# A change to a kernel

A Trainium2 kernel in raw Bass. Each change is traced through the code before it is run; then its result is given, and at the end why.

## The inputs

The reference program's inputs, by name, type and shape:

~~~text
x: float32 [1250, 512]
src: int32 [20000]
dst: int32 [20000]
edge_type_2: int32 [20000]
edge_type_8: int32 [20000]
edge_weight: float32 [20000]
L0_gnn_W: float32 [512, 1024]
L0_gnn_b: float32 [512]
L1_gnn_W: float32 [512, 512]
L1_gnn_a_src: float32 [8, 64]
L1_gnn_a_dst: float32 [8, 64]
L1_gnn_et_emb: float32 [8, 8]
L1_gnn_ln_gamma: float32 [512]
L1_gnn_ln_beta: float32 [512]
L2_gnn_W_self: float32 [512, 512]
L2_gnn_W_neigh: float32 [512, 512]
L2_gnn_bias: float32 [512]
L2_gnn_gamma: float32 [512]
L2_gnn_beta: float32 [512]
L3_gnn_basis1: float32 [30, 512, 512]
L3_gnn_att1: float32 [2, 30]
L3_gnn_gate_w1: float32 [2, 512, 1]
L3_gnn_root1: float32 [512, 512]
L3_gnn_bias1: float32 [512]
L3_gnn_basis2: float32 [30, 512, 512]
L3_gnn_att2: float32 [2, 30]
L3_gnn_gate_w2: float32 [2, 512, 1]
L3_gnn_root2: float32 [512, 512]
L3_gnn_bias2: float32 [512]
~~~

## The kernel

This version passes the check below. Parts that the changes do not touch are left out, as marked.

~~~python
import concourse.bass as bass
from concourse import mybir
from contextlib import ExitStack
import numpy as np
F32, BF16, I32 = mybir.dt.float32, mybir.dt.bfloat16, mybir.dt.int32
F32R, F16 = mybir.dt.float32r, mybir.dt.float16
ALU, ACT, AX = mybir.AluOpType, mybir.ActivationFunctionType, mybir.AxisListType
P = 128
N, E, D = 1250, 20000, 512
NB = -(-N // P)
NP = NB * P
EP, T = 125, 160
GT = 16
LB = 4
HI, LO = NP >> LB, 1 << LB
KO = HI + LO
PAIRS = E // 256 + NB
SLOTS = 2 * PAIRS
REL = 2
BUCKETS = REL * NB
SRC_PAIRS = -(-((E + BUCKETS * (P - 1)) // P + NB) // 16) * 8
# ... lines 22 to 27 stand in the diff
        nc.clear_and_free_semaphores(taken)
        nc.all_engine_barrier(sem_only=True)
    ctx.callback(give_back)
    def sem(what):
        taken.append(nc.alloc_semaphore(name=f"{name}_{what}_{nc.next_id()}"))
        return taken[-1]
    return sem
def chain(eng, sem):
    count = [0]
    def link(ins):
        count[0] += 1
        ins.then_inc(sem, 1)
        eng.wait_ge(sem, count[0])
    return link
def wait(eng, sem, value):
    if isinstance(value, int) and value <= 0:
        return
    eng.wait_ge(sem, value)
def peeled(eng, n, body, first=1, last=0):
    for i in range(first):
        body(i)
    with eng.Fori(first, n - last) as i:
        body(i)
    for i in range(n - last, n):
        body(i)
def is_first(i):
    return isinstance(i, int) and i == 0
def lagged(eng, steps, width, works, last=0):
    most = max(lag for lag, _ in works)
    def step(i):
        for u in range(width):
            for lag, work in works:
                back = -((u - lag) // width)
                if not (isinstance(i, int) and i < back):
                    work(i - back, u - lag + back * width)
    peeled(eng, steps, step, first=1 + most // width, last=last)
    for n in range(most):
        for lag, work in works:
            if n < lag:
                at = steps * width + n - lag
                work(at // width, at % width)
def constants():
    m = np.arange(HI)
    hb = P // LO
    c = {}
    c["ident"] = np.eye(P)
    e = np.arange(P)
    c["earlier"] = (e[None, :] < e[:, None]) * 1.0
# ... lines 76 to 81 stand in the diff
    c["head_of_feature"] = (feature // DH == np.arange(H)[None, None, :]).reshape(P, -1) * 1.0
    def on_his(a):
        return np.concatenate([a, np.zeros((P - HI, a.shape[1]))])
    same = m[:, None] // hb == m[None, :] // hb
    c["same_block"] = on_his(same * 1.0)
    c["lower_in_block"] = on_his((same & (m[:, None] < m[None, :])) * 1.0)
    c["first_of_lower_block"] = on_his(((m[:, None] % hb == 0) & (m[:, None] // hb < m[None, :] // hb)) * 1.0)
    c["block_head"] = on_his(np.tile(((m % hb == 0) & (m > 0))[:, None] * 1.0, (1, P)))
    cols, at = [], {}
    n = 0
    for k, v in c.items():
        at[k] = (n, n + v.shape[1])
        n += v.shape[1]
        cols.append(v)
    return np.concatenate(cols, 1).astype(np.float32), at
CONSTS, CAT = constants()
class Const:
    def __init__(self, tile):
        self.t = tile
# ... lines 101 to 170 stand in the diff
        ki = sb("key_int", [EP, T], I32)
        ti = sb("int_tmp", [EP, T], I32)
        hif = sb("hi_f", [EP, T], F32)
        lof = sb("lo_f", [EP, T], F32)
        onehot = sb("onehot", [EP, T, KO], BF16)
        onehotT = sb("onehotT", [KO, T, EP], BF16)
        cnt = sb("cnt", [HI, LO, T], F32)
        inc = sb("inc", [HI, LO, T], F32)
        pre = sb("prefix_parts", [HI, 2, LO, T], BF16)
        rankin = sb("rank_in_tile", [EP, T], F32)
        rankto = sb("rank_to_tile", [EP, T], F32)
# ... lines 182 to 186 left out
        with ExitStack() as c1:
# ... lines 188 to 193 left out
            transposed, counted, moved = sem("transposed"), sem("counted"), sem("moved")
# ... lines 195 to 223 left out
            def _(pe):
                def turn(g, _):
                    pe.wait_ge(onehots_ready, g * 2 + 2)
                    wait(pe, moved, g * 3)
# ... lines 228 to 239 left out
                def compare(g, _):
                    pe.wait_ge(moved, g * 3 + 2)
# ... lines 242 to 250 left out
            def _(act):
                with act.Fori(0, G) as g:
                    for w in range(2):
                        act.wait_ge(transposed, g * 2 + (w + 1))
                        nc.scalar.copy(
                            onehotT[:, bass.ds(g * GT + w * 8, 8), :], pt[:, w, :, 0:EP]).then_inc(moved, 1)
                    act.wait_ge(counted, g + 1)
                    nc.scalar.copy(cnt[:, :, bass.ds(g * GT, GT)].rearrange("p l t -> p t l"),
                                   pc[:, :, :]).then_inc(moved, 1)
        with ExitStack() as c1:
            sem = stage_semaphores(nc, c1, name)
            ps = c1.enter_context(nc.psum_tensor(f"{name}_pS", [HI, 4], F32))
# ... lines 263 to 270 left out
            def _(v):
# ... lines 272 to 296 left out
                with v.Fori(0, T // GT // 2) as g:
                    for w in range(2):
                        v.wait_ge(gathered, g * 2 + (w + 1))
                        nc.vector.tensor_tensor(
                            tmp[:, :, :, :], pg[:, w, :, :, :],
                            onehot[:, bass.ds(g * 2 * GT + w * GT, GT), HI:KO].unsqueeze(2).to_broadcast([EP, GT, 2, LO]),
                            ALU.mult).then_inc(taken, 1)
# ... lines 304 to 319 left out
            def _(pe):
# ... lines 321 to 332 left out
                def step(g):
                    for w in range(2):
                        wait(pe, taken, g * 2 + (w - 1))
                        for u in range(GT):
                            t = g * 2 * GT + (w * GT + u)
                            oh = onehotT[0:HI, bass.ds(t, 1), :].rearrange("p a n -> p (a n)")
                            ins = nc.tensor.matmul(
                                pg[:, w, u, :, :].rearrange("p n l -> p (n l)"), oh,
                                pre[:, :, :, bass.ds(t, 1)].rearrange("p n l a -> p (n l a)"), start=True, stop=True)
                        ins.then_inc(gathered, 1)
                peeled(pe, T // GT // 2, step)
def bucket_edges(nc, name, C, key, rel, packed, pair_block, tile_bucket, tile_bank, bucket_end, pos_p, pos_s, value):
    with ExitStack() as ctx:
        sb = lambda n, s, d: ctx.enter_context(nc.sbuf_tensor(f"{name}_{n}", s, d))
        sem = stage_semaphores(nc, ctx, name)
# ... lines 348 to 350 left out
        before = sb("before", [EP, BUCKETS, T], F32)
# ... lines 352 to 368 left out
        def _(v):
# ... lines 370 to 415 left out
            link(nc.vector.tensor_tensor(
                atleast[:, :, :], C.f("pair_start", 1).unsqueeze(1).to_broadcast([1, NB - 1, SRC_PAIRS]),
                start[0:1, 1:NB, 0].unsqueeze(2).to_broadcast([1, NB - 1, SRC_PAIRS]), ALU.is_ge))
            link(nc.vector.tensor_reduce(block_of[:, :], atleast[:, :, :].rearrange("p b j -> p j b"), AX.X, ALU.add))
            nc.vector.tensor_copy(pair_block, block_of[:, :])
            link(nc.vector.tensor_scalar(first_tile[:, :], starts[0:1, :], 1.0 / P, None, ALU.mult))
            nc.vector.tensor_copy(bucket_end[:, 0:BUCKETS - 1], first_tile[:, 1:BUCKETS])
            nc.vector.memset(bucket_end[:, BUCKETS - 1:BUCKETS], SRC_SLOTS)
            link(nc.vector.tensor_tensor(
                tile_after[:, :, :], C.f("iota_slot", 1).unsqueeze(1).to_broadcast([1, BUCKETS - 1, SRC_SLOTS]),
                first_tile[:, 1:BUCKETS].unsqueeze(2).to_broadcast([1, BUCKETS - 1, SRC_SLOTS]), ALU.is_ge))
# ... lines 427 to 429 left out
            link(nc.vector.tensor_scalar(tile_bucket, bucket_of[:, :], 1.0, None, ALU.add))
        @block.tensor
        def _(pe):
            pe.wait_ge(counted, 1)
            nc.tensor.matmul(pC[0:EP, 0, :], C.f("earlier", EP)[:, 0:EP], count[:, :], start=True, stop=True)
            nc.tensor.matmul(pC[:, 1, :], ones[:, :], count[:, :], start=True, stop=True,
# ... lines 436 to 442 stand in the diff
        ons = c1.enter_context(nc.sbuf_tensor(f"{name}_onehot_s", [EP, RING, 2, slots], F32))
        po = c1.enter_context(nc.psum_tensor(f"{name}_pO", [P, 2, D], F32))
        built, placed = sem("built"), sem("placed")
        if basis:
            basis.begin(c1, sem)
        block = c1.enter_context(nc.Block())
        if basis:
            @block.sync
            def _(sp):
                basis.load(sp)
            @block.scalar
            def _(act):
                basis.store(act)
        @block.vector
        def _(v):
# ... lines 458 to 463 stand in the diff
                    wait(v, placed, i * STEP + (u + 1 - RING))
                    nc.vector.tensor_scalar(onp[:, k, :], C.f("iota_p", EP), pos_p[:, bass.ds(t, 1)], None,
                                            ALU.is_equal)
                    if extra is not None:
                        nc.vector.tensor_scalar(ons[:, k, 1, :], C.f("iota_slot", EP)[:, 0:slots], pos_s[:, bass.ds(t, 1)],
                                                extra[:, bass.ds(t, 1)], ALU.is_equal, ALU.mult)
                    nc.vector.tensor_scalar(ons[:, k, 0, :], C.f("iota_slot", EP)[:, 0:slots], pos_s[:, bass.ds(t, 1)],
                                            value[:, bass.ds(t, 1)], ALU.is_equal, ALU.mult).then_inc(built, 1)
            peeled(v, T // STEP, step)
            v.wait_ge(placed, T)
            for n in values:
                nc.vector.tensor_copy(sorted_out[n], po[:, n, 0:slots])
        @block.tensor
        def _(pe):
            def step(i, first=False, last=False):
                for u in range(STEP):
                    pe.wait_ge(built, i * STEP + (u + 1))
                    for n in values:
# ... lines 482 to 495 stand in the diff
NSTEP = PAIRS // BODYP
def attention_pass(nc, name, C, table, idx, loc, pair_block, acc, weight, side):
    ns = H + 1
    with ExitStack() as ctx:
        sb = lambda n, s, d: ctx.enter_context(nc.sbuf_tensor(f"{name}_{n}", s, d))
        ps = lambda n, s, d: ctx.enter_context(nc.psum_tensor(f"{name}_{n}", s, d))
        sem = stage_semaphores(nc, ctx, name)
        rows = sb("rows", [P, BODYP, 2, D], F32)
        ohr = sb("onehot_ring", [P, 4, 2, P], F32)
        pS, pN = ps("pS", [P, 4, D], F32), ps("pN", [P, 4, D], F32)
        got = [sem(f"got{q}") for q in range(BODYP)]
        zeroed, built, weighted = sem("zeroed"), sem("onehot_built"), sem("weighted")
# ... lines 508 to 518 left out
        def _(v):
            nc.vector.memset(acc[:, :, :], 0.0).then_inc(zeroed, 1)
            nc.vector.memset(side[:, :, :], 0.0).then_inc(zeroed, 1)
            v.wait_ge(zeroed, 2)
            def build(i, u):
                wait(v, summed, i * BODYP + (u - 3))
                nc.vector.tensor_tensor(
                    ohr[:, u % 4, :, :], C.f("iota_p").unsqueeze(1).to_broadcast([P, 2, P]),
                    loc[:, bass.ds(i * 16 + u * 2, 2)].unsqueeze(2).to_broadcast([P, 2, P]),
                    ALU.is_equal).then_inc(built, 1)
            def multiply(i, u):
                v.wait_ge(got[u], (i + 1) * 32)
                r = rows[:, u, :, :].rearrange("p s (h d) -> p s h d", h=H)
                nc.vector.tensor_tensor(
                    r, r, weight[:, bass.ds(i * 16 + u * 2, 2), 0:H].unsqueeze(3).to_broadcast([P, 2, H, DH]),
                    ALU.mult).then_inc(weighted, 1)
# ... lines 535 to 546 left out
        def _(pe):
            def scatter(i, u):
                j = i * BODYP + u
                pe.wait_ge(built, j + 1)
# ... lines 551 to 563 left out
def count_edges(nc, name, C, loc, dst, tile_bucket, tile_bank, bucket_end, counts):
    RING, U = 4, 8
    with ExitStack() as ctx:
        sb = lambda n, s, d: ctx.enter_context(nc.sbuf_tensor(f"{name}_{n}", s, d))
        sem = stage_semaphores(nc, ctx, name)
# ... lines 569 to 573 left out
        iota_ready, zeroed, built, done, taken, emptied = (
            sem("iota_ready"), sem("zeroed"), sem("built"), sem("done"), sem("taken"), sem("emptied"))
        block = ctx.enter_context(nc.Block())
        @block.vector
        def _(v):
            nc.vector.memset(zero[:, :], 0.0).then_inc(zeroed, 1)
# ... lines 580 to 584 left out
            def build(i, u):
                t = i * U + u
                wait(v, done, t + 2 - RING)
                nc.vector.tensor_scalar(ohs[:, u % RING, :], iota_lo[:, :], loc[:, bass.ds(t, 1)], None, ALU.is_equal)
                nc.vector.tensor_scalar(ohd[:, u % RING, :], iota[:, :], dst[:, bass.ds(t, 1)], None, ALU.is_equal
                                        ).then_inc(built, 1)
            lagged(v, SRC_SLOTS // U, U, [(0, build)])
        @block.tensor
        def _(pe):
            pe.sem_inc(done, 1)
            def step(i):
                group = bass.ds(i * U, U)
                _, turn = nc.values_load_multi_w_load_instructions(
                    tile_bucket[0:1, group], (mybir.EngineType.PE,), min_val=1, max_val=BUCKETS,
                    skip_runtime_bounds_check_because="a sum of as many comparisons")
                _, bank = nc.values_load_multi_w_load_instructions(
                    tile_bank[0:1, group], (mybir.EngineType.PE,), min_val=0, max_val=1,
                    skip_runtime_bounds_check_because="a single bit")
                for u in range(U):
                    pe.wait_ge(emptied, turn[u] & 31)
                    pe.wait_ge(built, i * U + (u + 1))
                    for a, b in CH:
                        ins = nc.tensor.matmul(flat(pA[:, bass.ds(bank[u], 1), a:b]), ohs[:, u % RING, :],
                                               ohd[:, u % RING, a:b], start=False, stop=True, skip_group_check=True)
                    ins.then_inc(done, 1)
            peeled(pe, SRC_SLOTS // U, step)
        @block.scalar
        def _(act):
# ... lines 613 to 616 left out
            act.wait_ge(zeroed, 1)
# ... lines 618 to 628 left out
def store_counts(nc, name, ident, counts, both, by_target):
    with ExitStack() as ctx:
        sb = lambda n, s, d: ctx.enter_context(nc.sbuf_tensor(f"{name}_{n}", s, d))
        sem = stage_semaphores(nc, ctx, name)
# ... lines 633 to 635 left out
        added, laid, moved, moved_last = sem("added"), sem("laid"), sem("moved"), sem("moved_last")
        stored = [sem(f"stored{k}") for k in range(2)]
        block = ctx.enter_context(nc.Block())
        @block.tensor
        def _(pe):
            for k in range(BUCKETS):
                wait(pe, moved, k - 1)
# ... lines 643 to 648 left out
        def _(act):
            for k in range(BUCKETS):
                b, r = k // REL, k % REL
                if r == 0:
                    wait(act, stored[b % 2], b // 2 * 32)
                act.wait_ge(laid, k + 1)
                nc.scalar.copy(turned[:, b % 2, r, 0:2 * D], pT[:, k % 2, 0:2, :].rearrange("p a n -> p (a n)")
                               ).then_inc(moved, 1)
        @block.vector
        def _(v):
            for k in range(BUCKETS):
                b, r = k // REL, k % REL
                if r == 0:
                    wait(v, stored[b % 2], b // 2 * 32)
# ... lines 663 to 665 left out
                nc.vector.tensor_copy(turned[:, b % 2, r, 2 * D:NP], pT[:, k % 2, 2, 0:NP - 2 * D]).then_inc(moved_last, 1)
        @block.sync
        def _(sp):
            for b in range(NB):
                rows = slice(b * P, (b + 1) * P)
                sp.wait_ge(added, b + 1)
                sp.dma_start(both[rows, :], total[:, b % 2, :].bitcast(F32)).then_inc(stored[b % 2], 16)
                sp.wait_ge(moved, (b + 1) * REL)
                sp.wait_ge(moved_last, (b + 1) * REL)
                sp.dma_start(by_target[rows, :], turned[:, b % 2, :, :].rearrange("p r n -> p (r n)").bitcast(F32)
                             ).then_inc(stored[b % 2], 16)
            for k in range(2):
                sp.wait_ge(stored[k], NB // 2 * 32)
def edge_convolution(nc, name, C, identb, p_parts, q_table, idx, loc, pair_block, acc):
    RING, FR = BODYP, mybir.dt.float32r
    with ExitStack() as ctx:
        sb = lambda n, s, d: ctx.enter_context(nc.sbuf_tensor(f"{name}_{n}", s, d))
        ps = lambda n, s, d: ctx.enter_context(nc.psum_tensor(f"{name}_{n}", s, d))
        sem = stage_semaphores(nc, ctx, name)
        rows = sb("rows", [P, RING, 2, D], F32)
# ... lines 686 to 691 left out
        got = [sem(f"got{q}") for q in range(RING)]
        built, turned, turned_out, widened = (
# ... lines 694 to 697 left out
        def _(pool):
            for j in range(SRC_PAIRS):
                q = j % RING
                wait(pool, summed, j + 1 - RING)
# ... lines 702 to 705 left out
        def _(v):
            def build(i, u):
# ... lines 708 to 710 left out
                nc.vector.tensor_tensor(
                    ohb[:, u % 4, :, :], C.f("iota_p").unsqueeze(1).to_broadcast([P, 2, P]),
                    loc[:, bass.ds(i * 16 + u * 2, 2)].unsqueeze(2).to_broadcast([P, 2, P]),
                    ALU.is_equal).then_inc(built, 1)
# ... lines 715 to 728 left out
        def _(act):
            def evacuate(i, u):
# ... lines 731 to 733 left out
                nc.scalar.copy(ohT[:, u % 2, :, :], pT[:, u % 2, 0:2, :]).then_inc(turned_out, 1)
                wait(act, summed, j + (1 - RING))
                nc.scalar.copy(ohf[:, u, :, :], ohb[:, u % 4, :, :]).then_inc(widened, 1)
            def relu(i, u):
                act.wait_ge(summand, i * BODYP + (u + 1))
                nc.scalar.activation(rows[:, u, :, :], rows[:, u, :, :], ACT.Relu).then_inc(relued, 1)
            lagged(act, SRC_PAIRS // BODYP, BODYP, [(0, evacuate), (2, relu)])
        @block.tensor
        def _(pe):
            def turn(i, u):
                j = i * BODYP + u
                pe.wait_ge(built, j + 1)
# ... lines 746 to 770 left out
class BlockChain:
    def __init__(self, eng, sem, waited):
        self.eng, self.sem, self.waited, self.length = eng, sem, waited, None
# ... lines 774 to 779 left out
    def __call__(self, ins):
        self.count += 1
        ins.then_inc(self.sem, 1)
        self.eng.wait_ge(self.sem, self.base + self.count)
    def take_wait(self):
        self.eng.sem_inc(self.waited, 1)
class Normal:
    def __init__(self, nc, ctx, sem, name, per_block):
        sb = lambda n, w: ctx.enter_context(nc.sbuf_tensor(f"{name}_{n}", [P, w], F32))
# ... lines 789 to 806 left out
def node_stage(nc, name, X, ident, prepare, n_stats, weights, save, targets, narrow=None,
               keep_xT=None, ahead=None):
    nw = len(weights)
    with ExitStack() as ctx:
        sb = lambda n, s, d: ctx.enter_context(nc.sbuf_tensor(f"{name}_{n}", s, d))
        sem = stage_semaphores(nc, ctx, name)
# ... lines 813 to 819 left out
        py = ctx.enter_context(nc.psum_tensor(f"{name}_pY", [P, 2, nw, D], F32))
# ... lines 821 to 826 left out
        stored = [sem(f"stored{k}") for k in range(2)]
# ... lines 828 to 833 left out
        def two_behind(eng, first, second):
            def step(i):
                for k in range(2):
                    first(i * 2 + k, k)
                    if not is_first(i):
                        second(i * 2 + (k - 2), k, i - 1)
# ... lines 840 to 871 left out
        if ahead:
            @block.gpsimd
            def _(pool):
                def step(i):
                    for k in range(2):
                        b = i * 2 + k
                        wait(pool, normed, b - 1)
                        pool.sem_inc(s_pool, 1)
                        ahead[1](b, k).then_inc(went_ahead, 1)
# ... lines 881 to 883 left out
        def _(pe):
# ... lines 885 to 890 left out
            def multiply(b, k):
                pe.wait_ge(xcopied, b + 1)
                if n_dve:
                    wait(pe, dve_out, b - 1)
                wait(pe, act_out, b - 1)
                for w in range(nw):
                    for c in range(4):
                        ins = nc.tensor.matmul(py[:, k, w, :], xt[:, k, c, :], weights[w][0][:, c, :],
                                               start=c == 0, stop=c == 3)
                if narrow:
                    wait(pe, gated, b)
                    for c in range(4):
                        ins = nc.tensor.matmul(pn[:, k, :], xt[:, k, c, :], narrow[0][:, c, :],
                                               start=c == 0, stop=c == 3)
                ins.then_inc(multiplied, 1)
            def step(i):
                for k in range(2):
                    turn(i * 2 + k, k)
                    if k or not is_first(i):
                        multiply(i * 2 + (k - 1), 1 - k)
# ... lines 911 to 913 left out
        def _(act):
            def copy_x(b, k):
# ... lines 916 to 919 left out
                nc.scalar.copy(xt[:, k, :, :], pt[:, :, :]).then_inc(xcopied, 1)
                if save:
                    nc.scalar.copy(flat(X[:, bass.ds(b, 1), :]), xn[:, k, :]).then_inc(saved, 1)
            def finish(b, k, rounds):
# ... lines 924 to 931 left out
                if on_act:
                    wait(act, stored[k], rounds * (16 * len(tabled)))
# ... lines 934 to 938 left out
            def step(i):
                for k in range(2):
                    normal.roots(act, i * 2 + k)
                    if not is_first(i):
                        finish(i * 2 + (k - 2), k, i - 1)
                    copy_x(i * 2 + k, k)
# ... lines 945 to 948 left out
        def _(sp):
            with sp.Fori(0, NB // 2) as i:
                for k in range(2):
                    b = i * 2 + k
                    rows = sp.snap(b * P)
# ... lines 954 to 956 left out
                    for w in tabled:
                        sp.dma_start(targets[w][bass.ds(rows, P), :], yr[:, k, w, :]).then_inc(stored[k], 16)
            for k in range(2):
                sp.wait_ge(stored[k], NB // 2 * 16 * len(tabled))
class Normal3:
    def __init__(self, nc, ctx, sem, name, n_stats):
        sb = lambda n, w: ctx.enter_context(nc.sbuf_tensor(f"{name}_{n}", [P, NB, n_stats, w], F32))
# ... lines 964 to 989 left out
class Banks:
# ... lines 991 to 996 left out
    def at(self, g):
# ... lines 998 to 1000 left out
class Projection:
    def __init__(self, nc, stage, ident, banks, pt, xt, gates, sems, rows, split, own):
        self.nc, self.base, self.ident, self.banks, self.pt, self.xt, self.gates = nc, stage * NB, ident, banks, pt, xt, gates
        self.turned, self.copied, self.multiplied, self.gated, self.high_out = sems
        self.rows, self.split, self.own = rows, split, own
        self.nw = len(split) + 1
        self.first = banks.reserve(NB * self.nw)
# ... lines 1008 to 1014 left out
    def copy(self, act, b):
        at = self.base + b
        act.wait_ge(self.turned, at + 1)
        wait(act, self.multiplied, at - 1)
        self.nc.scalar.copy(self.xt[:, b % 2, :, :], self.pt[:, :, :]).then_inc(self.copied, 1)
    def multiply(self, pe, b):
        pe.wait_ge(self.copied, self.base + b + 1)
        for w, weights in enumerate([s[0] for s in self.split] + [self.own[0]]):
            g = self.first + b * self.nw + w
            self.banks.wait_free(pe, g)
            for c in range(4):
                ins = self.nc.tensor.matmul(self.banks.at(g), self.xt[:, b % 2, c, :], weights[:, c, :],
                                            start=c == 0, stop=c == 3)
        ins.then_inc(self.multiplied, 1)
# ... lines 1029 to 1045 left out
class Aggregation:
    def __init__(self, nc, stage, relations, banks, number, sems, count_rows, parts):
        self.nc, self.base, self.relations, self.banks, self.number = nc, stage * NB, relations, banks, number
        self.loaded, self.summed = sems
        self.count_rows, self.parts = count_rows, parts
        self.first = banks.reserve(NB)
    def load(self, sp, b):
        wait(sp, self.summed, self.base + b - 1)
        sp.dma_start(self.number[:, b % 2, 0:self.relations * NB, :].bitcast(F32), self.count_rows(b)
                     ).then_inc(self.loaded[b % 2], 16)
    def sum(self, pe, b, source):
        K = self.relations * NB
        pe.wait_ge(self.loaded[b % 2], ((self.base + b) // 2 + 1) * 16)
        self.banks.wait_free(pe, self.first + b)
# ... lines 1060 to 1068 left out
def dense_layers(nc, name, C, X, acc, side, V, W, part, gate_rows, product, edges_to, edges_from,
# ... lines 1070 to 1072 left out
    with ExitStack() as ctx:
        sb = lambda n, s, d: ctx.enter_context(nc.sbuf_tensor(f"{name}_{n}", s, d))
        sem = stage_semaphores(nc, ctx, name)
# ... lines 1076 to 1080 left out
        banks = Banks(ctx.enter_context(nc.psum_tensor(f"{name}_pY", [P, Banks.COUNT, D], F32)), sem("emptied"))
# ... lines 1082 to 1086 left out
        loaded, summed = [sem(f"loaded{k}") for k in range(2)], sem("summed")
        fetched, stored = sem("fetched"), sem("stored")
# ... lines 1089 to 1107 left out
        def _(sp):
# ... lines 1109 to 1123 left out
            for b in range(NB):
                sp.wait_ge(finished, 2 * NB + b + 1)
                n = min(P, N - b * P)
                sp.dma_start(out[b * P:b * P + n, :], held[0:n, b, :]).then_inc(stored, 16)
            sp.wait_ge(stored, 16 * NB)
# ... lines 1129 to 1280 left out
class TurnWeights:
    def __init__(self, nc, name, ident, pairs):
        self.nc, self.name, self.ident, self.pairs = nc, name, ident, pairs
    def begin(self, ctx, sem):
# ... lines 1285 to 1287 left out
        self.loaded = [sem(f"weights_loaded{k}") for k in range(2)]
        self.turned, self.copied = sem("weights_turned"), sem("weights_copied")
    def load(self, sp):
        for m, (w, _) in enumerate(self.pairs):
            wait(sp, self.turned, (m - 1) * 4)
            sp.dma_start(self.raw[:, m % 2, :, :], w.rearrange("(c p) i -> p c i", p=P)).then_inc(self.loaded[m % 2], 16)
    def turn(self, pe):
        for m in range(len(self.pairs)):
            pe.wait_ge(self.loaded[m % 2], (m // 2 + 1) * 16)
# ... lines 1297 to 1303 left out
    def copy(self, act):
        for m, (_, out) in enumerate(self.pairs):
            for ic in range(4):
                g = m * 4 + ic
                act.wait_ge(self.turned, g + 1)
                self.nc.scalar.copy(out[:, ic, :], self.pt[:, g % 2, :, :].rearrange("p o n -> p (o n)")
                                    ).then_inc(self.copied, 1)
GS = 4
# ... lines 1312 to 1317 left out
def edge_scores(nc, name, C, identb, est, edt, src_lo, src_block, loc, pair_block, es_out, ed_out,
                emb, types, weight, factor):
    U = 4
    STEPS = SLOTS // GS // U
    with ExitStack() as ctx:
        sb = lambda n, s, d: ctx.enter_context(nc.sbuf_tensor(f"{name}_{n}", s, d))
        ps = lambda n, s, d: ctx.enter_context(nc.psum_tensor(f"{name}_{n}", s, d))
        sem = stage_semaphores(nc, ctx, name)
# ... lines 1326 to 1339 left out
        built, turned, copied, looked = sem("built"), sem("turned"), sem("copied"), sem("looked")
# ... lines 1341 to 1361 left out
        def _(v):
# ... lines 1363 to 1366 left out
            def build(i, u):
                wait(v, turned, i * U + (u - 1))
                s = bass.ds((i * U + u) * GS, GS)
                for n, col in ((0, src_lo), (1, loc)):
                    nc.vector.tensor_tensor(oh[:, u % 2, n, :, :],
                                            C.f("iota_p").unsqueeze(1).to_broadcast([P, GS, P]),
                                            col[:, s].unsqueeze(2).to_broadcast([P, GS, P]),
                                            ALU.is_equal).then_inc(built, 1)
                wait(v, masked, i * U + (u - U + 1))
                nc.vector.tensor_tensor(ohb[:, u, :, :],
                                        C.f("iota_p")[:, 0:NB].unsqueeze(1).to_broadcast([P, GS, NB]),
                                        src_block[:, s].unsqueeze(2).to_broadcast([P, GS, NB]),
                                        ALU.is_equal).then_inc(built, 1)
            def mask(i, u):
                g = i * U + u
                v.wait_ge(built, g * 3 + 3)
# ... lines 1383 to 1386 left out
                nc.vector.tensor_tensor(
                    mine[:, u % 2, :, :, :],
                    pl[:, u % 2, 0:ES].rearrange("p (s b h) -> p s h b", h=H, b=NB),
                    ohb[:, u, :, :].unsqueeze(2).to_broadcast([P, GS, H, NB]), ALU.mult).then_inc(masked, 1)
# ... lines 1391 to 1395 left out
            def step(i):
                for u in range(U):
                    build(i, u)
                    for lag, work in ((2, mask), (3, take)):
                        if u >= lag:
                            work(i, u - lag)
                        elif not isinstance(i, int):
                            work(i - 1, U + u - lag)
# ... lines 1404 to 1410 left out
        def _(act):
            def step(i):
                for u in range(U):
                    g = i * U + u
                    act.wait_ge(turned, g + 1)
                    wait(act, looked, g - 1)
                    nc.scalar.copy(ohT[:, u % 2, :, :, :], pT[:, u % 2, :, :, :]).then_inc(copied, 1)
            peeled(act, STEPS, step)
        @block.tensor
        def _(pe):
            pe.wait_ge(tables, 1)
            def turn(i, u):
                g = i * U + u
                pe.wait_ge(built, g * 3 + 2)
# ... lines 1425 to 1444 left out
            def step(i):
                for u in range(U):
                    turn(i, u)
                    if u:
                        look(i, u - 1)
                    elif not isinstance(i, int):
                        look(i - 1, U - 1)
# ... lines 1452 to 1454 left out
L = SLOTS // PAIRS * P
def attention_weights(nc, name, C, es, ed, factor, loc, block_f, wt, turner):
    with ExitStack() as ctx:
        sb = lambda n, s, d: ctx.enter_context(nc.sbuf_tensor(f"{name}_{n}", s, d))
# ... lines 1459 to 1461 left out
        first = sb("e_and_carried", [PAIRS, H, L], F32)
# ... lines 1463 to 1476 left out
        sem = stage_semaphores(nc, ctx, name)
# ... lines 1478 to 1506 left out
        def _(v):
# ... lines 1508 to 1516 left out
            nc.vector.tensor_tensor(scored[:, :, 0:H], es[:, :, :], factor[:, :, :], ALU.mult).then_inc(scored_ready, 1)
# ... lines 1518 to 1562 left out
        def _(pe):
            turner.turn(pe)
            pe.wait_ge(scored_ready, 1)
            for c in range(EC):
                by_pair = scored[:, :, c].rearrange("p (j q) -> p q j", q=2)
                for q in range(2):
                    at = c % 2 * L + q * P
# ... lines 1570 to 1581 left out
            for h in range(H):
                for q in range(2):
                    at = (h % 2 * 2 + q) * PAIRS
                    ins = nc.tensor.transpose(pT[:, h // 2, at:at + PAIRS], t1[:, h, q * P:(q + 1) * P],
# ... lines 1586 to 1591 left out
    link(nc.vector.tensor_single_scalar(itmp[:, 1, :], v, 255, ALU.bitwise_and))
    link(nc.vector.tensor_scalar(loc[:, :], itmp[:, 1, :], 1.0, None, ALU.subtract))
    for out, shift, mask in outs:
        link(nc.vector.tensor_scalar(itmp[:, 1, :], v, shift, mask, ALU.logical_shift_right, ALU.bitwise_and))
        link(nc.vector.tensor_copy(out, itmp[:, 1, :]))
def gnn(nc, ins, consts, out):
    dram = lambda n, s: nc.dram_tensor(n, s, F32, kind="Internal").ap()
# ... lines 1599 to 1605 stand in the diff
        keep = lambda n, s, d: top.enter_context(nc.sbuf_tensor(n, s, d))
        C = Const(keep("const_table", [P, CONSTS.shape[1]], F32))
        identb = keep("identb", [P, P], BF16)
        ends = ("src", "dst")
        n_pairs = {"src": SRC_PAIRS, "dst": PAIRS}
        pairs = {k: keep(f"pair_block_{k}", [1, n_pairs[k]], I32) for k in ends}
        block_of_pair = keep("block_of_pair", [P, PAIRS], F32)
# ... lines 1613 to 1616 left out
        basis = [Basis(nc, f"basis{l}", ins[f"L3_gnn_basis{l + 1}"], ins[f"L3_gnn_att{l + 1}"], tab[f"w{l + 1}"])
                 for l in range(2)]
        with ExitStack() as ctx:
            sb = lambda n, s, d: ctx.enter_context(nc.sbuf_tensor(n, s, d))
            raw = sb("edge_ints", [EP, 4, T], I32)
            fld = sb("edge_fields", [EP, 6, T], F32)
            SRC, DST, T2, T8, WT, REL1 = range(6)
            with ExitStack() as c1:
# ... lines 1625 to 1628 left out
                def _(sp):
                    for n, k in enumerate(("src", "dst", "edge_type_2", "edge_type_8")):
                        sp.dma_start(raw[:, n, :], ins[k].rearrange("(p t) -> p t", t=T)).then_inc(edges_in, 16)
                    sp.dma_start(fld[:, WT, :], ins["edge_weight"].rearrange("(p t) -> p t", t=T)).then_inc(edges_in, 16)
# ... lines 1633 to 1648 left out
            bucket_edges(nc, "src", C, f(SRC), f(REL1), [(f(DST), 1 << SH1)], pairs["src"][:, :], tile_bucket[:, :],
                         tile_bank[:, :], bucket_end[:, :], pos_p, pos_s, value)
# ... lines 1651 to 1654 left out
            with ExitStack() as c1:
                counts = c1.enter_context(nc.sbuf_tensor("counts", [P, NB, REL, NP], F32))
                dst = c1.enter_context(nc.sbuf_tensor("dst_of_src", [P, SRC_SLOTS], F32))
# ... lines 1658 to 1671 left out
        W = [keep(f"weights{n}", [P, 4, D], F32) for n in range(3)]
# ... lines 1673 to 1676 left out
        with ExitStack() as ctx:
# ... lines 1678 to 1721 left out
            def _(v):
# ... lines 1723 to 1727 left out
                nc.vector.tensor_tensor(
                    a_heads[:, :, :, :],
                    C.f("head_of_feature").rearrange("p (c h) -> p c h", c=4).unsqueeze(2).to_broadcast([P, 4, 2, H]),
                    a_in[:, :, :].unsqueeze(3).to_broadcast([P, 4, 2, H]), ALU.mult).then_inc(a_spread, 1)
# ... lines 1732 to 1739 left out
        with ExitStack() as ctx:
            p_parts = [ctx.enter_context(nc.sbuf_tensor(f"p_{n}", [P, NB, D], mybir.dt.float32r))
                       for n in ("high", "low")]
            node_stage(nc, "n0", X, C.f("ident"), take_x, 0,
                       [(W[0], "bias_split", (V["L0_gnn_b"], p_parts)), (W[1], "table", None)], False,
                       [None, tab["q"]])
            edge_convolution(nc, "e0", C, identb, p_parts, tab["q"], idx["q"], loc["src"], pairs["src"], acc)
# ... lines 1747 to 1751 left out
        node_stage(nc, "n1", X, C.f("ident"), norm_of_sum, 1, [(W[2], "table", None)], True, [tab["h"]],
                   narrow=(score_w, (est, edt)))
        with ExitStack() as ctx:
            es, ed, factor = (ctx.enter_context(nc.sbuf_tensor(f"edge_{n}", [P, SLOTS, H], F32))
                              for n in ("e_src", "e_dst", "factor"))
            edge_scores(nc, "scores", C, identb, est, edt, src_lo, src_block, loc["dst"], pairs["dst"], es, ed,
                        ins["L1_gnn_et_emb"], types[:, :], weight[:, :], factor)
            turner = TurnWeights(nc, "w2", C.f("ident"), [(ins["L2_gnn_W_neigh"], W[0]), (ins["L2_gnn_W_self"], W[1])])
            attention_weights(nc, "att", C, es, ed, factor, loc["dst"][:, :], block_of_pair[:, :],
                              wt, turner)
# ... lines 1762 to 1768 stand in the diff
            return ins[f"L3_gnn_gate_w{l + 1}"][r, :, :].rearrange("f a -> (f a)").partition_broadcast(P)
        gate_rows = [[vec[:, 2 * l + r, :] for r in range(REL)] for l in range(2)]
        dense_layers(nc, "dense", C, X, acc, side, V, W, part, gate_rows, vec[:, 4:6, :], edges_to, edges_from,
                     rel_weights, gate_source, out)
_INS = ["x", "src", "dst", "edge_type_2", "edge_type_8", "edge_weight", "L0_gnn_W", "L0_gnn_b", "L1_gnn_W",
        "L1_gnn_a_src", "L1_gnn_a_dst", "L1_gnn_et_emb", "L1_gnn_ln_gamma", "L1_gnn_ln_beta", "L2_gnn_W_self",
# ... lines 1775 to 1777 left out
def kernel(**inputs):
# ... lines 1779 to 1784 left out
    consts = nc.dram_tensor("constants", CONSTS.shape, _mybir.dt.float32, kind="ExternalInput").ap()
# ... lines 1786 to 1793 left out
~~~

## The check

Each version is built for the chip and then run in the instruction-level simulator with its race detector on. The run must end, and the outputs must be finite and agree with the reference within bounds. A version can fail by a data race, a semaphore race, a deadlock, NaN or inf, wrong values, a read of memory that it has not written, or a refusal by the build. The simulator fills memory that was never written with NaN and refuses most reads of bytes that still belong to an earlier tile.

## Change 1, to the kernel above

~~~diff
--- before.py
+++ after.py
@@ -22,6 +22,8 @@
 SRC_SLOTS = 2 * SRC_PAIRS
 assert SRC_PAIRS * 2 >= (E + BUCKETS * (P - 1)) // P + NB
 H, DH = 8, 64
+BASES = 30
+BCH, BGR, BW = 16, 8, 4096
 def stage_semaphores(nc, ctx, name):
     taken = []
     def give_back():
@@ -76,6 +78,7 @@
     c["iota_hi"] = np.tile(np.arange(HI), (P, 1))
     c["iota_lo"] = np.tile(np.arange(LO), (P, 1))
     c["iota_p"] = np.tile(np.arange(P), (P, 1))
+    c["chunk_of_row"] = (e[:, None] // BGR == np.arange(BCH)[None, :]) * 1.0
     c["pair_start"] = np.tile(np.arange(SRC_PAIRS) * 256, (P, 1))
     c["iota_slot"] = np.tile(np.arange(SRC_SLOTS), (P, 1))
     feature = np.arange(D // P)[None, :, None] * P + e[:, None, None]
@@ -101,70 +104,88 @@
     def f(self, name, parts=P):
         a, b = CAT[name]
         return self.t[0:parts, a:b]
-BASES = 30
-BCH = 4
-BW = 4096
 class Basis:
-    PIECES = D * D // BCH // BW
-    STEPS = PIECES // 2
+    GROUPS = -(-BASES // BGR)
+    PARTS = D * D // (BCH * BW)
+    STEPS = PARTS * GROUPS // 2
     def __init__(self, nc, name, basis, att, wtab):
         self.nc, self.name, self.att = nc, name, att
-        self.src = basis.rearrange("b i o -> b (i o)").rearrange("b (c f) -> c b f", c=BCH)
-        self.dst = wtab
+        self.src = basis.rearrange("b i o -> b (i o)").rearrange("b (f c w) -> c b f w", c=BCH, w=BW)
+        self.dst = wtab.rearrange("r (f c w) -> r c f w", c=BCH, w=BW)
     def begin(self, ctx, sem):
-        nc, K = self.nc, BCH * BASES
+        nc, K = self.nc, BCH * BGR
         sb = lambda n, s, d: ctx.enter_context(nc.sbuf_tensor(f"{self.name}_{n}", s, d))
-        self.mix = sb("mix", [K, 32], F32)
+        self.of_row = sb("att_of_row", [K, self.GROUPS, REL], F32)
+        self.mix = sb("mix", [K, self.GROUPS, REL, BCH], F32)
         self.piece = sb("piece", [K, 2, BW], F32)
         self.wout = sb("wout", [P, 2, 2, D], F32)
         self.ps = ctx.enter_context(nc.psum_tensor(f"{self.name}_ps", [P, 4, D], F32))
-        self.zeroed, self.mixed = sem("mix_zeroed"), sem("mix_in")
+        self.zeroed, self.att_in, self.mixed = sem("att_zeroed"), sem("att_in"), sem("mix_in")
         self.loaded = [sem(f"basis_loaded{k}") for k in range(2)]
         self.stored = [sem(f"basis_stored{k}") for k in range(2)]
         self.used, self.moved = sem("piece_used"), sem("basis_moved")
+    def bases(self, g):
+        return min(BGR, BASES - g * BGR)
     def clear_mix(self):
-        self.nc.vector.memset(self.mix[:, :], 0.0).then_inc(self.zeroed, 1)
+        self.nc.vector.memset(self.of_row[:, :, :], 0.0).then_inc(self.zeroed, 1)
+    def make_mix(self, v, chunk_of_row):
+        v.wait_ge(self.att_in, 16 * BCH * self.GROUPS)
+        shape = [BCH * BGR, self.GROUPS * REL, BCH]
+        self.nc.vector.tensor_tensor(self.mix[:, :, :, :].rearrange("p g r c -> p (g r) c"),
+                                     self.of_row[:, :, :].rearrange("p g r -> p (g r)").unsqueeze(2).to_broadcast(shape),
+                                     chunk_of_row.unsqueeze(1).to_broadcast(shape), ALU.mult).then_inc(self.mixed, 1)
     def load(self, eng):
         eng.wait_ge(self.zeroed, 1)
+        def piece(m):
+            k, g, f = m % 2, m % self.GROUPS, m // self.GROUPS
+            wait(eng, self.used, m - 1)
+            for to, at in self.rows(g, self.piece[:, k, :], self.src[:, g * BGR:g * BGR + self.bases(g), f, :]):
+                eng.dma_start(to, at).then_inc(self.loaded[k], 16)
+        for m in range(2):
+            piece(m)
         with self.nc.allow_non_contiguous_dma("60 attention weights, once"):
-            for c in range(BCH):
+            for g in range(self.GROUPS):
+                for c in range(BCH):
+                    n = self.bases(g)
+                    eng.dma_start(self.of_row[c * BGR:c * BGR + n, g, :],
+                                  self.att[:, g * BGR:g * BGR + n].rearrange("r b -> b r")).then_inc(self.att_in, 16)
+        for m in range(2, self.PARTS * self.GROUPS):
+            piece(m)
+    def rows(self, g, to, at):
+        n = self.bases(g)
+        if n == BGR:
+            return [(to, at)]
+        return [(to.rearrange("(c b) w -> c b w", b=BGR)[:, 0:n, :], at)]
+    def start_multiply(self, pe):
+        pe.wait_ge(self.mixed, 1)
+    def multiply(self, pe, m):
+        k, g, f = m % 2, m % self.GROUPS, m // self.GROUPS
+        pe.wait_ge(self.loaded[k], (m // 2 + 1) * 16)
+        if g == 0:
+            wait(pe, self.moved, (f - 1) * 2)
+        for s in range(2):
+            for q in range(4):
+                at = (s * 4 + q) * D
+                ins = self.nc.tensor.matmul(self.ps[32 * q:32 * q + 32, f % 2 * 2 + s, :],
+                                            self.mix[:, g, :, :].rearrange("p r c -> p (r c)"),
+                                            self.piece[:, k, at:at + D], start=g == 0, stop=g == self.GROUPS - 1,
+                                            skip_group_check=True)
+        ins.then_inc(self.used, 1)
+    def store(self, act):
+        for f in range(self.PARTS):
+            k = f % 2
+            act.wait_ge(self.used, (f + 1) * self.GROUPS)
+            wait(act, self.stored[k], f // 2 * 16 * 4 * REL)
+            for s in range(2):
+                self.nc.scalar.copy(self.wout[:, k, s, :], self.ps[:, k * 2 + s, :]).then_inc(self.moved, 1)
+            act.wait_ge(self.moved, (f + 1) * 2)
+            for q in range(4):
                 for r in range(REL):
-                    eng.dma_start(self.mix[c * BASES:(c + 1) * BASES, r * BCH + c:r * BCH + c + 1],
-                                  self.att[r:r + 1, :].rearrange("r b -> b r")).then_inc(self.mixed, 16)
-        def step(i):
-            for k in range(2):
-                wait(eng, self.used, (i * 2 + (k - 1)) * 2)
-                for c in range(BCH):
-                    eng.dma_start(self.piece[c * BASES:(c + 1) * BASES, k, :],
-                                  self.src[c, :, bass.ds((i * 2 + k) * BW, BW)]).then_inc(self.loaded[k], 16)
-        peeled(eng, self.STEPS, step)
-    def start_multiply(self, pe):
-        pe.wait_ge(self.mixed, 16 * BCH * REL)
-    def multiply(self, pe, i, k):
-        pe.wait_ge(self.loaded[k], (i + 1) * (16 * BCH))
-        for s in range(2):
-            wait(pe, self.moved, i * 4 + (k * 2 + s - 3))
-            for q in range(4):
-                f = (s * 4 + q) * D
-                ins = self.nc.tensor.matmul(self.ps[32 * q:32 * q + 32, k * 2 + s, :], self.mix[:, :],
-                                            self.piece[:, k, f:f + D], start=True, stop=True,
-                                            skip_group_check=True)
-            ins.then_inc(self.used, 1)
-    def store(self, act):
-        def step(i):
-            for k in range(2):
-                wait(act, self.stored[k], i * 64)
-                for s in range(2):
-                    act.wait_ge(self.used, i * 4 + (k * 2 + s + 1))
-                    self.nc.scalar.copy(self.wout[:, k, s, :], self.ps[:, k * 2 + s, :]).then_inc(self.moved, 1)
-                act.wait_ge(self.moved, i * 4 + (k * 2 + 2))
-                for q in range(4):
-                    act.dma_start(
-                        self.dst[:, bass.ds((i * 2 + k) * BW, BW)].rearrange("r (s f) -> r s f", s=2)[:, :, q * D:(q + 1) * D],
-                        self.wout[32 * q:32 * q + REL * BCH, k, :, :]).then_inc(self.stored[k], 16)
-        peeled(act, self.STEPS, step)
+                    act.dma_start(self.dst[r, :, f, :].rearrange("c (s q o) -> c s q o", s=2, q=4)[:, :, q, :],
+                                  self.wout[32 * q + r * BCH:32 * q + (r + 1) * BCH, k, :, :]
+                                  ).then_inc(self.stored[k], 16)
         for k in range(2):
-            act.wait_ge(self.stored[k], self.STEPS * 64)
+            act.wait_ge(self.stored[k], self.PARTS // 2 * 16 * 4 * REL)
 def sort_edges(nc, name, C, identb, key, packed, pair_block, block_f, pos_p, pos_s, value):
     with ExitStack() as ctx:
         sb = lambda n, s, d: ctx.enter_context(nc.sbuf_tensor(f"{name}_{n}", s, d))
@@ -436,7 +457,7 @@
                              skip_group_check=True).then_inc(summed, 1)
 def place_edges(nc, name, C, slots, pos_p, pos_s, value, extra, sorted_out, basis=None):
     values = [0] if extra is None else [0, 1]
-    RING, STEP = 4, 8 if basis is None else T // Basis.STEPS
+    RING, STEP = 4, 8 if basis is None else T // (2 * Basis.STEPS)
     with ExitStack() as c1:
         sem = stage_semaphores(nc, c1, name)
         onp = c1.enter_context(nc.sbuf_tensor(f"{name}_onehot_p", [EP, RING, P], F32))
@@ -458,6 +479,8 @@
             if basis:
                 basis.clear_mix()
             def step(i):
+                if basis and is_first(i):
+                    basis.make_mix(v, C.f("chunk_of_row"))
                 for u in range(STEP):
                     k = u % RING
                     t = i * STEP + u
@@ -482,14 +505,12 @@
                         ins = nc.tensor.matmul(po[:, n, 0:slots], onp[:, u % RING, :], ons[:, u % RING, n, :],
                                                start=first and u == 0, stop=last and u == STEP - 1)
                     ins.then_inc(placed, 1)
-                    if basis and u % (STEP // 2) == STEP // 2 - 1:
-                        if first and u < STEP // 2:
-                            basis.start_multiply(pe)
-                        basis.multiply(pe, i, u // (STEP // 2))
-            step(0, first=True)
-            with pe.Fori(1, T // STEP - 1) as i:
-                step(i)
-            step(T // STEP - 1, last=True)
+            for i in range(T // STEP):
+                step(i, i == 0, i == T // STEP - 1)
+                if basis:
+                    if i == 0:
+                        basis.start_multiply(pe)
+                    basis.multiply(pe, i)
 def flat(ap):
     return ap.rearrange("p a n -> p (a n)")
 BODYP = 8
@@ -1599,7 +1620,7 @@
     edges_to, edges_from = dram("tab_edges_to", [NP, NP]), dram("tab_edges_from", [NP, REL * NP])
     tab = {n: dram(f"tab_{n}", s) for n, s in {
         "q": [NP, D], "h": [NP, D],
-        "w1": [REL * BCH, D * D // BCH], "w2": [REL * BCH, D * D // BCH]}.items()}
+        "w1": [REL, D * D], "w2": [REL, D * D]}.items()}
     VECS = ["L0_gnn_b", "L1_gnn_ln_gamma", "L1_gnn_ln_beta", "L2_gnn_bias", "L2_gnn_gamma", "L2_gnn_beta",
             "L3_gnn_bias1", "L3_gnn_bias2"]
     with ExitStack() as top:
@@ -1762,7 +1783,7 @@
         attention_pass(nc, "e1", C, tab["h"], idx["h"], loc["dst"], pairs["dst"], acc, wt, side)
         part = keep("parts", [P, REL, 2, NB, D], F32R)
         def rel_weights(l):
-            return [(W[r][:, :, :], tab[f"w{l + 1}"][r * BCH:(r + 1) * BCH, :].rearrange("c (p o) -> p c o", o=D))
+            return [(W[r][:, :, :], tab[f"w{l + 1}"][r, :].rearrange("(c p o) -> p c o", p=P, o=D))
                     for r in range(REL)] + [
                         (W[2][:, :, :], ins[f"L3_gnn_root{l + 1}"].rearrange("(c p) o -> p c o", p=P))]
         def gate_source(l, r):
~~~

### Trace

1. Inventory, in diff order.
 - Constants: `BASES = 30` and `BW = 4096` move up, `BCH` goes from 4 to 16 and `BGR = 8` is new. Const table gains `chunk_of_row` [128, 16].
 - `Basis`: GROUPS, PARTS and STEPS replace PIECES. New SBUF `of_row`, larger `mix`, `piece` with 128 rows. New semaphore `att_in`; `mixed` now comes from VectorE. load, multiply and store are rewritten; the four PSUM banks of `ps` are kept.
 - `place_edges`: `STEP` becomes `T // (2 * Basis.STEPS)`. VectorE calls `make_mix` on the first step. TensorE unrolls and calls `basis.multiply(pe, i)` once per step.
 - `gnn`: `tab["w1"]` and `tab["w2"]` become [REL, D*D]; `rel_weights` views change.

2. Numbers. GROUPS = ceil(30/8) = 4. PARTS = 262144 / 65536 = 4. STEPS = 4 * 4 // 2 = 8. New STEP = 160 // 16 = 10, with T // STEP = 16 steps, so m runs 0..15 = PARTS * GROUPS. The old STEP was 160 // 8 = 20. The call passing `basis` is left out, but the parameter and the `basis` list exist for it.

3. Names. `e` is set before the new const line; BGR and BCH are set before `constants()`. Const rows e with e // 8 == c mark chunk c, matching partition c * 8 + b. Growth is 64 bytes here and 448 bytes between old and new `mix` (128 to 512), so space is no matter.

4. Can the start hang? VectorE clears `of_row` and increments `zeroed`. SP waits `zeroed` >= 1 and loads pieces 0 and 1, whose waits on `used` are -1 and 0 and are skipped. It then issues 4 * 16 = 64 attention DMAs, each adding 16: 1024. `make_mix` waits 16 * 16 * 4 = 1024. Nothing there depends on TensorE. Piece 2 waits `used` >= 1, after multiply 0, which needs `mixed` and loaded[0] >= 16. No cycle.

5. `make_mix` operands: out [128, 8, 16], `of_row` as [128, 8] broadcast, the constant as [128, 1, 16] broadcast; all in SBUF from partition 0. Rows 6 and 7 of each chunk in group 3 keep the memset zero, ordered by `zeroed` and then `att_in`. Closed.

6. Piece loads. For full groups, `to` is [128, 4096] and `at` is [16, 8, 4096]: equal in elements, unequal in shape; whether the builder takes this is not shown. For group 3 the destination is `to.rearrange("(c b) w -> c b w", b=BGR)[:, 0:n, :]`, where dim 1 steps whole partitions inside SBUF. The Trainium skill's DMA page warns that such an SBUF pattern builds and mis-addresses, because only dim 0 gives the partition. So m = 3, 7, 11, 15 carry a real hazard. How the simulator treats it is not printed; it remains a secondary finding. Unwritten rows 6 and 7 of slot 1 at m = 3 hold piece 1's data, against zero weights, so no NaN arises from those.

7. Piece reuse: piece m waits `used` >= m - 1, hence multiply m - 2 done, the last reader of slot m % 2. One DMA per piece gives loaded[k] = (m // 2 + 1) * 16; at most one DMA per semaphore is in flight. Closed.

8. Accumulation: for part f, g = 0 starts and g = 3 stops in bank f % 2 * 2 + s, quadrant q. Each quadrant has its own start, and the Trainium skill's PSUM page makes the zero region bank by quadrant, so the four q do not clear one another. The bank is reused at f = 2 after `moved` >= 2, both copies of part 0. The `po` banks are separate tensors. Closed.

9. Store: f waits `used` >= 4, 8, 12, 16; stored[k] for f = 2 waits 128 = 8 DMAs * 16, all issued on it so far. The end waits 256 per k. Shapes are [16, 2, 512] on both sides. The flat order f, c, w is the original matrix order, so `rel_weights` reads rows as (c p o) correctly. Closed.

10. The one-hot ring under the new STEP. VectorE has `k = u % RING`, `t = i * STEP + u`, then `wait(v, placed, i * STEP + (u + 1 - RING))`, then writes `onp[:, k, :]` and `ons[:, k, 0, :]`. TensorE reads `onp[:, u % RING, :]` and increments `placed` once per t. Does the slot follow t % 4 across steps? 20 % 4 = 0 under the old STEP; 10 % 4 = 2 now.
 - i = 0: u = 0..9 take slots 0,1,2,3,0,1,2,3,0,1. Tile 8 is in slot 0, tile 9 in slot 1.
 - i = 1, u = 0, t = 10: slot 0 again, two tiles after tile 8. The wait is `placed` >= 10 + 1 - 4 = 7, which means tiles 0..6 done. Slot 0 needs tile 8 done, `placed` >= 9.
 - t = 11: slot 1, wait 8, needed 10.
 - t = 12: slot 2, wait 9, last user t = 6, fine.
 - Middle, i = 7: t = 70 waits 67 while tile 68 in slot 0 needs 69. Last step, i = 15: t = 150 waits 147, needs 149.

11. Does another line order tile 8's read before tile 10's write? `make_mix` waits only in i = 0. `built` runs from VectorE to TensorE, the wrong direction. The back edge of `eng.Fori` is one engine's own loop. `multiply` waits on TensorE delay it further and do not hold VectorE. Once `placed` is 7, VectorE may write slot 0 for t = 10 while the matmul of tile 8 reads it, or before it reads it. Nothing orders them, on either `onp` or `ons`, and the effect recurs at each of the 15 step boundaries. If the overwrite wins, tile 8 is placed with tile 10's one-hots; the race detector sees the unordered pair first.

12. Remaining: VectorE's last `v.wait_ge(placed, T)` sees 160 = 16 * 10 increments. `start`/`stop` of `po` land at t = 0 and t = 159. Closed.

13. Ranking. The ring overwrite at t = 10 is unordered on every schedule, as the wait is 7 and the need is 9. The partition-stepping DMA of group 3 and the shape mismatch of full groups are possible build or value faults behind it. The forecast is a data race on the one-hot ring between VectorE's writes and TensorE's reads.

Verdict before the run: it fails with a data race (chance of passing: 4 in 100).

### Result

The version was refused by the build.

~~~text
AssertionError: Cannot rearrange SBTensorHandle or PSumTensorHandle across different partitions
  line 473, in _: basis.load(sp)
  line 153, in load: piece(m)
  line 142, in piece: for to, at in self.rows(g, self.piece[:, k, :], self.src[:, g * BGR:g * BGR + self.bases(g), f, :]):
  line 158, in rows: return [(to.rearrange("(c b) w -> c b w", b=BGR)[:, 0:n, :], at)]
~~~

## Trying a fix

Step 6 found the rearrange in `rows`: with `n` = 6 the SBUF `(c b)` split is what the AssertionError refuses, at m = 3. Loading bases 22 to 29 keeps one DMA and its 16 counts. Step 10's separate ring race is mended too: STEP 10 needs a RING dividing it.

~~~diff
--- before.py
+++ after.py
@@ -140,6 +140,6 @@
             k, g, f = m % 2, m % self.GROUPS, m // self.GROUPS
             wait(eng, self.used, m - 1)
-            for to, at in self.rows(g, self.piece[:, k, :], self.src[:, g * BGR:g * BGR + self.bases(g), f, :]):
-                eng.dma_start(to, at).then_inc(self.loaded[k], 16)
+            low = min(g * BGR, BASES - BGR)
+            eng.dma_start(self.piece[:, k, :], self.src[:, low:low + BGR, f, :]).then_inc(self.loaded[k], 16)
         for m in range(2):
             piece(m)
@@ -148,13 +148,8 @@
                 for c in range(BCH):
                     n = self.bases(g)
-                    eng.dma_start(self.of_row[c * BGR:c * BGR + n, g, :],
+                    eng.dma_start(self.of_row[(c + 1) * BGR - n:(c + 1) * BGR, g, :],
                                   self.att[:, g * BGR:g * BGR + n].rearrange("r b -> b r")).then_inc(self.att_in, 16)
         for m in range(2, self.PARTS * self.GROUPS):
             piece(m)
-    def rows(self, g, to, at):
-        n = self.bases(g)
-        if n == BGR:
-            return [(to, at)]
-        return [(to.rearrange("(c b) w -> c b w", b=BGR)[:, 0:n, :], at)]
     def start_multiply(self, pe):
         pe.wait_ge(self.mixed, 1)
@@ -458,5 +453,5 @@
 def place_edges(nc, name, C, slots, pos_p, pos_s, value, extra, sorted_out, basis=None):
     values = [0] if extra is None else [0, 1]
-    RING, STEP = 4, 8 if basis is None else T // (2 * Basis.STEPS)
+    RING, STEP = (4, 8) if basis is None else (5, T // (2 * Basis.STEPS))
     with ExitStack() as c1:
         sem = stage_semaphores(nc, c1, name)
~~~

Every piece is now one 128-partition load without an SBUF rearrange. In group 3 the repeated bases 22 and 23 sit in rows 0 and 1 of each chunk, where `of_row` stays zero, so each base counts once. With RING 5, tile 10 waits for 6 placed tiles, which covers tile 5 in slot 0. The fifth slot costs at most about 2 KiB per partition if `slots` is 192. What remains is that space and the build's view of the new patterns. Chance of passing: 84 in 100.

The patched version passed the check.

The run confirms that the build takes the whole-tile loads and that the outputs agree; it was not run on a chip. The patch cures the build fault; the ring hunk was not run alone, so it is not proven. It gives up some SBUF for a fifth ring slot and loads bases 22 and 23 twice. "STEP 10 needs a RING dividing it" is too strong: slots taken from t on both engines would also do. Sixteen loads of six rows for group 3, with the `loaded` counts adapted, are another way.

## Why change 1 failed

An SBUF operand takes its partitions from one dimension, and the builder's message forbids a rearrange across them. The DMA page of the Trainium skill says that an SBUF view `(k p) f -> p k f` "Builds and runs but mis-addresses"; here such a view was refused outright. Before the change each chunk had its own DMA into a plain slice, `self.piece[c * BASES:(c + 1) * BASES, k, :]`.

The ring has its own rule, from the code and not from a run: slots counted by `u` restart at each step, so the wait fits only where `STEP` is a multiple of `RING`.

On a chip. The build refuses this version, so no program exists and nothing reaches a chip.

The trace in hindsight. Step 6 quoted the deciding line and cited the right page, then left "How the simulator treats it" open and called it secondary. Step 13 put it behind a race. Even so, a refusal while the kernel is built comes before any simulated race, and all numbers in the branch are fixed in Python, so the build was certain to reach this call.

Step 6 also doubted the [128, 4096] against [16, 8, 4096] DMA. The patched version issues such a DMA for every piece and passed.

The ring fault of steps 10 and 11 follows from the printed code, but no run showed it: the build refused the failing version, and the patched version changes both places at once.

Step 3 miscounts: `mix` grows from 128 to 512 bytes, which is 384, not 448.

To carry over. When a change splits the partition axis of an SBUF operand with `rearrange`, even in a branch taken only for a short last group, find the first trip that takes it and count a build refusal ahead of any race.
